# A change to a kernel

A Trainium2 kernel in raw Bass for eight cores. Each change is traced through the code before it is run; then its result is given, and at the end why.

## The inputs

From the reference program:

~~~python
kernel_name = 'mk_prb_d1_jaxref_2048_1448e3'
def setup_inputs(seed: int = 0):
    np.random.seed(seed)
    _w = jnp.asarray
    def _L0_attn_setup():
        import jax, jax.numpy as jnp
        import numpy as np
        B, T, D, S = (8, 4096, 2048, 64)
        key = jax.random.key(seed)
        ks = jax.random.split(key, 7)
        sd_in = 1.0 / np.sqrt(D)
        sd_s = 1.0 / np.sqrt(S)
        x = jax.random.normal(ks[0], (B, T, D), jnp.float32)
        Wa = jax.random.uniform(ks[1], (S, D), jnp.float32, -sd_in, sd_in)
        ba = jax.random.uniform(ks[2], (S,), jnp.float32, -sd_in, sd_in)
        Wb = jax.random.uniform(ks[3], (S, D), jnp.float32, -sd_in, sd_in)
        bb = jax.random.uniform(ks[4], (S,), jnp.float32, -sd_in, sd_in)
        Wout = jax.random.uniform(ks[5], (D, S), jnp.float32, -sd_s, sd_s)
        bout = jax.random.uniform(ks[6], (D,), jnp.float32, -sd_s, sd_s)
        return {'x': x, 'Wa': Wa, 'ba': ba, 'Wb': Wb, 'bb': bb, 'Wout': Wout, 'bout': bout}
    _L0_attn_in = _L0_attn_setup()
    def _L0_ffn_setup():
        import jax, jax.numpy as jnp
        import numpy as np
        B, S, D_IN, D_OUT = (4, 2048, 2048, 2048)
        EPS = 1e-10
        key = jax.random.key(seed)
        kx, kw, kb = jax.random.split(key, 3)
        x = jax.random.normal(kx, (B, S, D_IN), dtype=jnp.float32)
        weight = jax.random.normal(kw, (D_OUT, D_IN), dtype=jnp.float32) * 0.02
        bias = jax.random.normal(kb, (D_OUT,), dtype=jnp.float32) * 0.02
        return {'x': x, 'weight': weight, 'bias': bias}
    _L0_ffn_in = _L0_ffn_setup()
    _d = {
        "L0_attn_x": _L0_attn_in["x"],
        "L0_attn_Wa": _L0_attn_in["Wa"],
        "L0_attn_ba": _L0_attn_in["ba"],
        "L0_attn_Wb": _L0_attn_in["Wb"],
        "L0_attn_bb": _L0_attn_in["bb"],
        "L0_attn_Wout": _L0_attn_in["Wout"],
        "L0_attn_bout": _L0_attn_in["bout"],
        "L0_ffn_weight": _L0_ffn_in["weight"],
        "L0_ffn_bias": _L0_ffn_in["bias"],
    }
    _x0 = _d["L0_attn_x"]
    _d["L0_attn_x"] = jax.random.normal(jax.random.fold_in(jax.random.key(seed), 1), (8, 4096, 2048), dtype=_x0.dtype)
    del _x0
    return _d
~~~

## The kernel

This version passes the check below. Parts that the changes do not touch are left out, as marked.

~~~python
import numpy as np
from contextlib import ExitStack
import concourse.bass as bass
import concourse.mybir as mybir
from concourse.bass_utils import run_bass_kernel_spmd
F32 = mybir.dt.float32
BF16 = mybir.dt.bfloat16
F16 = mybir.dt.float16
F8 = mybir.dt.float8e4
I32 = mybir.dt.int32
I16 = mybir.dt.int16
AF = mybir.ActivationFunctionType
OP = mybir.AluOpType
AX = mybir.AxisListType
T, D, S = 4096, 2048, 64
TT = 128
NT = T // TT
NCH = D // 128
NQ = 4
QW = D // NQ
NBANK = 6
# ... lines 22 to 28 stand in the diff
EPS_LN = 1e-5
ABS_ACT = [c for c in range(NCH - 1) if c % 2 == 0]
ABS_DVE = [c for c in range(NCH - 1) if c % 2 == 1]
N_AA = len(ABS_ACT) + 2
N_AD = len(ABS_DVE) + 2
RND_DVE = [0, 4, 8, 12, 15]
RND_ACT = [c for c in range(NCH) if c not in RND_DVE]
PIECES = [(0, HD), (HD, D)]
NPC = len(PIECES)
PLAIN = ([(1, 2)] + [(0, q) for q in range(NQ)] + [(1, 0), (1, 1), (1, 3)]
         + [(2, q) for q in range(NQ)] + [(3, 2), (3, 3), (3, 0), (3, 1)])
# ... lines 40 to 70 stand in the diff
def normed(t, half):
    return POS[t] + 1 if t < TURNED else TURNED + 2 * (POS[t] - TURNED) + half + 1
def build():
    nc = bass.Bass("TRN2", target_bir_lowering=False)
    x_d = nc.dram_tensor("x", [T, D], F32, kind="ExternalInput").ap()
    wt_d = nc.dram_tensor("wt", [D - 128, D], F32, kind="ExternalInput").ap()
    wl_d = nc.dram_tensor("wl", [2 * 128, HD], F32, kind="ExternalInput").ap()
    wab_d = nc.dram_tensor("wab", [128, NCH * 128], F32, kind="ExternalInput").ap()
    bab_d = nc.dram_tensor("bab", [128, 1], F32, kind="ExternalInput").ap()
    wo_d = nc.dram_tensor("wo", [S, D], F32, kind="ExternalInput").ap()
    bo_d = nc.dram_tensor("bo", [1, D], F32, kind="ExternalInput").ap()
    bi_d = nc.dram_tensor("bi", [1, D], F32, kind="ExternalInput").ap()
    idn_d = nc.dram_tensor("idn", [128, 128], F16, kind="ExternalInput").ap()
    y_d = nc.dram_tensor("y", [T, D], F32, kind="ExternalOutput").ap()
    with ExitStack() as est:
        e = est.enter_context
        def sb(name, shape, dt):
            return e(nc.sbuf_tensor(name, shape, dt))
        def sem(name):
            return e(nc.semaphore(name))
# ... lines 91 to 97 stand in the diff
        wo1 = sb("wo1", [128, QW], BF16)
        sa = sb("sa", [64, 2 * TT], F32)
        sb0 = sb("sb0", [64, 2 * TT], F32)
        hs = sb("hs", [64, 2 * TT], F32)
        h_in = sb("h_in", [64, 1], F32)
        bab = sb("bab_s", [128, 1], F32)
        sidn = sb("sidn", [128, 128], F16)
        ones = sb("ones", [128, 128], F32)
        acc = sb("acc", [128, N_AA + N_AD + 1], F32)
        scl = sb("scl", [128, 1], F32)
        inv = sb("inv", [128, 1], F32)
        ninv = sb("ninv", [128, 1], F32)
# ... lines 110 to 122 left out
        s_x = [sem(f"s_x{i}") for i in range(NSX)]
        s_st = [sem(f"s_st{i}") for i in range(NSX)]
        s_w = [sem(f"s_w{c}") for c in range(NCH)]
        s_wl = sem("s_wl")
        s_idn = sem("s_idn")
        s_bab = sem("s_bab")
        s_bo = sem("s_bo")
        s_bi = sem("s_bi")
        s_wabl = sem("s_wabl")
        s_wol = sem("s_wol")
        s_wo2 = sem("s_wo2")
        s_brow = sem("s_brow")
        s_ms = sem("s_ms")
        s_aa = sem("s_aa")
        s_ad = sem("s_ad")
        s_sum = sem("s_sum")
        s_inv = sem("s_inv")
        s_hrow = sem("s_hrow")
# ... lines 141 to 147 stand in the diff
        s_mv = sem("s_mv")
        s_stats = sem("s_stats")
        s_xnb = sem("s_xnb")
        s_tr = sem("s_tr")
        s_xnT = sem("s_xnT")
        s_dt = [sem(f"s_dt{h}") for h in range(2)]
        s_ab = sem("s_ab")
        s_tanh = sem("s_tanh")
        s_scan = sem("s_scan")
        s_hsb = sem("s_hsb")
        s_unit = sem("s_unit")
        s_ev = sem("s_ev")
        s_v = sem("s_v")
        block = e(nc.Block())
        ptr = pt[:, :].bitcast(F16)
        def wslot(c):
            return wbuf[:, c * D:(c + 1) * D]
        wh = wbuf[:, :].bitcast(F16)
        def wpart(c, lo, hi):
            return wh[:, 2 * D * c + lo:2 * D * c + hi]
# ... lines 168 to 175 stand in the diff
            return wpair(slot, lo, lo + QW // 2).bitcast(F8) if n == 2 else \
                wpart(slot, lo, lo + QW // 2).bitcast(F8)
        def sin(i):
            return wpart(HC + i - 1, QW, HD)
        wint = xnT[:, 3 * D:4 * D].bitcast(I16)
# ... lines 181 to 187 stand in the diff
            if b == NBANK:
                return pt[:, :]
            return pu[:, b * QW:(b + 1) * QW]
        def sfac(n, i):
            c = {1: 0, 2: 1, 3: 2, 4: 3 + n % 2}[i]
            return wpart(c, HD, D)
# ... lines 194 to 238 stand in the diff
        TAILB = 3
        @block.sync
        def _(sync):
# ... lines 242 to 255 stand in the diff
                        out=xT(t, half * HD, (half + 1) * HD).rearrange(
                            "p (c w) -> p c w", c=HC),
                        in_=xnb[:, half, :]).then_inc(s_dt[half], 16)
            load(0)
            load(1)
            for c in range(NCH - 1):
# ... lines 262 to 264 left out
            c = NCH - 1
            sync.dma_start(out=wbuf[:, c * D:c * D + HD],
                           in_=wl_d[0:128, :]).then_inc(s_w[c], 16)
            sync.dma_start(out=wbuf[:, c * D + HD:(c + 1) * D],
                           in_=wl_d[128:256, :]).then_inc(s_wl, 16)
            sync.wait_ge(s_w[c], 16)
            sync.wait_ge(s_wl, 16)
            load(2)
            load(3)
# ... lines 274 to 285 stand in the diff
            for p in range(2, NP):
                m = p + 2
                a, b = 2 * p, 2 * p + 1
# ... lines 289 to 308 stand in the diff
                    if p + 1 < NP:
                        store(a, HD, D, done(p, "R"))
                    else:
                        store(a, HD, HD + QW, done(p, "R", 0))
                        store(a, HD + QW, HD + QW + QW // 2, done(p, "R"))
                        store(a, HD + QW + QW // 2, D, done(p, "R") + 1)
            for i in range(NSX):
                tiles = len(range(i, NT, NSX))
                more = 32 if i == (NT - 2) % NSX else 0
                sync.wait_ge(s_st[i], 32 * tiles + more)
        @block.scalar
        def _(scalar):
            scalar.dma_start(out=sidn[:, :], in_=idn_d[:, :]).then_inc(s_idn, 16)
            scalar.dma_start(out=xs(4)[64:65, :], in_=bo_d[:, :]).then_inc(s_bo, 16)
            scalar.dma_start(out=xs(5)[64:65, :], in_=bi_d[:, :]).then_inc(s_bi, 16)
            def norm(t):
                scalar.wait_ge(s_stats, POS[t] + 1 if t >= TURNED or t in (2, 3) else
                               t // 2 * 2 + 2)
                if t == 3:
                    scalar.wait_ge(s_tern, NCH + NPC - 1)
                elif 4 <= t < TURNED:
                    scalar.wait_ge(s_unit, last_use(t - 4))
                i = t % 4
                if t < TURNED:
                    scalar.activation(xT(t), xs(t), AF.Identity, bias=nmr[:, i:i + 1],
# ... lines 334 to 345 stand in the diff
                scalar.wait_ge(s_xnb, normed(t, 1))
                i = t % 4
                scalar.activation(xs(t), xs(t), AF.Identity, bias=nmr[:, i:i + 1],
                                  scale=p1r[:, i:i + 1]).then_inc(s_v, 1)
            def evict_T(t, half):
                scalar.wait_ge(s_tr, 2 * POS[t] + half + 1)
                scalar.copy(xT(t, half * HD, (half + 1) * HD), ptr
                            ).then_inc(s_xnT, 1)
            def gates(n):
# ... lines 355 to 357 left out
                scalar.activation(sa[:, :], pab[0:64, 0:2 * TT], AF.Tanh,
                                  bias=bab[0:64, :])
                scalar.activation(sb0[:, :], pab[64:128, 0:2 * TT], AF.Tanh,
# ... lines 361 to 369 stand in the diff
                                      AF.Identity, bias=0.0, scale=inv[0:64, :])
                    scalar.activation(hD[64:128, i * TT:(i + 1) * TT], hs[:, TT:2 * TT],
                                      AF.Identity, bias=0.0, scale=ninv[0:64, :])
                    half = slice(64 * i, 64 * (i + 1))
                    scalar.activation(hD[half, 2 * TT:3 * TT], hs[:, 0:TT], AF.Identity,
                                      bias=0.0, scale=(inv, ninv)[i][0:64, :])
                scalar.activation(hA[0:64, 2 * i * TT:2 * (i + 1) * TT], hs[:, :],
                                  AF.Identity, bias=0.0, scale=inv[0:64, :]
                                  ).then_inc(s_hsb, 1)
            def absum(c, i, lo, hi):
                scalar.wait_ge(s_w[c], 16)
                if hi > HD and lo > 0:
# ... lines 382 to 438 left out
        def _(vector):
# ... lines 440 to 442 left out
            def stats(t):
                vector.wait_ge(s_x[t % NSX], 16 * (t // NSX + 1))
                lo = (t % 2) * 24
                for q in range(4):
                    vector.bn_stats(bst[:, lo + 6 * q:lo + 6 * q + 6],
                                    xs(t, 512 * q, 512 * (q + 1)))
                vector.drain()
                i = 2 * (t % 4)
                vector.bn_aggr(mv[:, i:i + 2], bst[:, lo:lo + 24]).then_inc(s_mv, 1)
            def scan(n):
                vector.wait_ge(s_tanh, n + 1)
                if n >= 1:
                    vector.wait_ge(s_hsb, n)
                vector.tensor_tensor_scan(hs[:, :], sa[:, :], sb0[:, :], h_in[:, 0:1],
                                          OP.mult, OP.add).then_inc(s_scan, 1)
                vector.drain()
                vector.tensor_copy(h_in[:, 0:1], hs[:, 2 * TT - 1:2 * TT])
            def add_to(out, b):
                vector.scalar_tensor_tensor(out, bank(b), scl[:, :], out,
                                            OP.mult, OP.add).then_inc(s_ev, 1)
            def plain(u):
                t, q = PLAIN[u]
                vector.wait_ge(s_v, POS[t] + 1)
                vector.wait_ge(s_unit, u + 1)
                add_to(xs(t, q * QW, (q + 1) * QW), PBANK[u])
            def take(p, k):
                t, lo = target(p, k)
                b = unit_bank(p, k)
                vector.wait_ge(s_v, POS[t] + 1)
# ... lines 472 to 474 left out
                vector.wait_ge(s_unit, unit_no(p, k))
                add_to(xs(t, lo, lo + QW), b)
                if tail(p, k):
                    vector.wait_ge(s_ev, unit_no(p, k))
                    vector.wait_ge(s_unit, unit_no(p, k) + 1)
                    out = xs(t, lo + QW // 2, lo + QW)
                    vector.scalar_tensor_tensor(
                        out, bank(TAILB)[:, QW // 2:QW], scl[:, :], out,
                        OP.mult, OP.add).then_inc(s_ev, 1)
            def absum(c, i, lo, hi):
# ... lines 485 to 487 left out
                vector.tensor_reduce(acc[:, N_AA + i:N_AA + i + 1],
                                     wbuf[:, c * D + lo:c * D + hi], axis=AX.X,
                                     op=OP.add, apply_absolute_value=True
                                     ).then_inc(s_ad, 1)
            def ternary(c):
                of = wint if c in RND_DVE else wslot(c).bitcast(I16)[:, 0:D]
                if c in RND_DVE:
                    vector.wait_ge(s_rnv, RND_DVE.index(c) + NPC)
                else:
                    vector.wait_ge(s_rnd, RND_ACT.index(c) + 1)
                vector.tensor_scalar(wpart(c, 0, D), of, -1.0, 1.0,
                                     OP.max, OP.min).then_inc(s_tern, 1)
            def rounded(c):
# ... lines 501 to 537 stand in the diff
                a, b = 2 * n, 2 * n + 1
                if n < TURNED // 2:
                    vector.wait_ge(s_xnT, 4 * n + 4)
                else:
                    for half in range(2):
                        vector.wait_ge(s_dt[half], 16 * (2 * n + 2 - TURNED))
                vector.tensor_tensor(sfac(n, 1), xT(b, 0, HD), xT(b, HD, D), OP.add
                                     ).then_inc(s_S, 1)
                vector.tensor_tensor(sfac(n, 3), xT(a, 0, HD), xT(b, 0, HD), OP.subtract
                                     ).then_inc(s_S, 1)
            def s2(n):
                vector.wait_ge(s_S, 4 * (n - 2) + 2)
                vector.tensor_tensor(sfac(n, 2), sfac(n, 1), xT(2 * n, 0, HD),
                                     OP.subtract).then_inc(s_S, 1)
            def s4(n):
                vector.wait_ge(s_S, 4 * (n - 2) + 3)
                vector.tensor_tensor(sfac(n, 4), xT(2 * n, HD, D), sfac(n, 2),
                                     OP.subtract).then_inc(s_S, 1)
# ... lines 556 to 559 left out
            vector.tensor_tensor(wocv[64:65, :], xs(4)[64:65, :], xs(5)[64:65, :],
                                 OP.add).then_inc(s_brow, 1)
# ... lines 562 to 570 left out
            for i, (lo, hi) in enumerate(PIECES):
                vector.tensor_scalar(wint[:, lo:hi], wslot(0)[:, lo:hi],
                                     inv[:, :], None, OP.mult).then_inc(s_rnv, 1)
                vector.wait_ge(s_rnv, i + 1)
                vector.tensor_scalar(wpart(0, lo, hi), wint[:, lo:hi],
                                     -1.0, 1.0, OP.max, OP.min).then_inc(s_tern, 1)
            for c in range(NCH):
                if c > 0:
                    ternary(c)
                if c == 5:
                    stats(2)
                elif c == 8:
                    stats(3)
                elif c == 13:
                    scan(0)
                elif c == 9:
                    vector.tensor_scalar(ninv[:, :], inv[:, :], -1.0, None, OP.mult
                                         ).then_inc(s_inv, 1)
                if c + 2 in RND_DVE:
                    rounded(c + 2)
            stats(4)
            stats(5)
# ... lines 593 to 600 stand in the diff
            plain(8)
            plain(9)
            stats(ORD[6])
            t3(4)
# ... lines 605 to 619 stand in the diff
            plain(15)
            scan(2)
            for p in range(2, NP):
# ... lines 623 to 663 stand in the diff
            used = {}
            def turn(t, half):
                if half == 0:
                    tensor.wait_ge(s_xnb, POS[t] + 1)
                if POS[t] > 0 or half > 0:
                    tensor.wait_ge(s_xnT, 2 * POS[t] + half)
                if t == 2 and half == 0:
                    tensor.wait_ge(s_ev, 1)
                for c in range(8):
                    lo = half * HD + 128 * c
                    ins = tensor.transpose(ptr[:, 128 * c:128 * (c + 1)],
                                           xT(t, lo, lo + 128), sidn[:, :])
                ins.then_inc(s_tr, 1)
            def gate(n):
                if n < TURNED // 2:
                    tensor.wait_ge(s_xnT, 4 * n + 4)
                else:
                    for half in range(2):
                        tensor.wait_ge(s_dt[half], 16 * (2 * n + 2 - TURNED))
# ... lines 683 to 702 left out
            def plain_mix(u):
                t, q = PLAIN[u]
                tensor.wait_ge(s_hsb, t // 2 + 1)
                tensor.matmul(bank(PBANK[u]), hA[:, (t % 4) * TT:(t % 4 + 1) * TT],
                              wocv[:, q * QW:(q + 1) * QW], start=False, stop=True
                              ).then_inc(s_unit, 1)
            def plain(u):
                plain_part(u, 0, NCH)
                plain_mix(u)
            def products(p, lname, rname, h, out, lo, hi, start):
                for c in range(QC if rname[0] in "bt" else HC):
                    ins = tensor.matmul(out[:, lo:hi], left(p, lname, c),
                                        right(rname, c, h)[:, lo:hi],
                                        start=(start and c == 0), stop=False,
                                        skip_group_check=True)
# ... lines 718 to 728 stand in the diff
                else:
                    if p == 2:
                        tensor.wait_ge(s_wo2, 64)
                    at = i if kind == "hd" else 2
                    lhs = hD[:, at * TT:(at + 1) * TT]
                    rhs = wo2[:, h * QW + lo:h * QW + hi] if kind == "hd" else \
                        wo1[:, lo:hi]
                return tensor.matmul(out[:, lo:hi], lhs, rhs, start=False, stop=True,
                                     skip_group_check=True)
            def unit(p, k):
                name, h = units(p)[k]
                lname, rname, kind, _, _ = (INNER if name in INNER else OUTER)[name]
                b = unit_bank(p, k)
# ... lines 742 to 757 stand in the diff
                        products(p, lname, rname, h, bank(at), lo, lo + QW // 2,
                                 at == TAILB)
                        state(p, kind, h, bank(at), lo, lo + QW // 2
                              ).then_inc(s_unit, 1)
                    return
                ins = products(p, lname, rname, h, bank(b), 0, QW, fresh)
                if kind is not None:
                    ins = state(p, kind, h, bank(b), 0, QW)
                ins.then_inc(s_unit, 1)
            tensor.wait_ge(s_idn, 16)
            turn(0, 0)
# ... lines 769 to 777 left out
            tensor.wait_ge(s_w[NCH - 2], 16)
            busy(5)
            tensor.wait_ge(s_w[NCH - 1], 16)
# ... lines 781 to 788 left out
            for c in range(NCH):
                if c == 0:
                    tensor.wait_ge(s_tern, 1)
                    for u in (1, 2, 5, 6):
                        plain_part(u, 0, 1)
                    tensor.wait_ge(s_tern, 2)
                    for u in (3, 4, 0):
                        plain_part(u, 0, 1)
                else:
                    tensor.wait_ge(s_tern, c + NPC)
# ... lines 799 to 822 left out
            turn(4, 0)
            plain(11)
            turn(4, 1)
            plain(12)
            turn(5, 0)
            plain(13)
            turn(5, 1)
            plain(14)
            gate(2)
            plain(15)
            for p in range(2, NP):
# ... lines 834 to 840 stand in the diff
            g.memset(magic[:, :], MAGIC)
            g.memset(two_i[:, :], 2)
            def chain(first, last):
                k = last - first + 1
                i = first % 4
                both = mv[:, 2 * i:2 * (i + k)].rearrange("p (t s) -> p s t", s=2)
                r = yr[:, i:i + k]
                u, m, h = uu[:, 0:k], msq[:, 0:k], shi[:, 0:k]
                g.wait_ge(s_mv, POS[last] + 1)
                if last >= 4:
                    g.wait_ge(s_xnb, normed(last - 4, 1))
                    g.wait_ge(s_v, POS[last - 4] + 1)
                g.drain()
                g.tensor_scalar(u, both[:, 1, :], EPS_LN, None, OP.add)
                g.drain()
                g.tensor_tensor(h, u.bitcast(I32), two_i[:, 0:k], OP.divide)
                g.drain()
                g.tensor_tensor(r.bitcast(I32), magic[:, 0:k], h, OP.subtract)
                g.tensor_scalar(u, u, -0.5, None, OP.mult)
                cols = [slice(c, c + 1) for c in range(k)]
                for _i in range(3):
                    g.drain()
                    for c in cols:
                        g.tensor_scalar(m[:, c], r[:, c], r[:, c], u[:, c],
                                        OP.mult, OP.mult)
                    g.drain()
                    for c in cols:
                        g.tensor_scalar(r[:, c], m[:, c], 1.5, r[:, c],
                                        OP.add, OP.mult)
                g.drain()
                for c in cols:
                    g.tensor_scalar(nmr[:, i + c.start:i + c.stop], both[:, 0, c], -1.0,
# ... lines 873 to 878 stand in the diff
            g.dma_start(out=bab[:, :], in_=bab_d[:, :]).then_inc(s_bab, 16)
            g.dma_start(out=wocv[0:64, :], in_=wo_d[:, :]).then_inc(s_wol, 16)
            g.wait_ge(s_inv, 1)
            for i in range(4):
# ... lines 883 to 915 stand in the diff
           L0_attn_Wout, L0_attn_bout, L0_ffn_weight, L0_ffn_bias):
    f32 = np.float32
    x = np.ascontiguousarray(np.asarray(L0_attn_x, dtype=f32))
    wab = np.concatenate([np.asarray(L0_attn_Wa, dtype=f32),
                          np.asarray(L0_attn_Wb, dtype=f32)], axis=0)
    wab = np.ascontiguousarray(wab.reshape(128, NCH, 128).transpose(2, 1, 0)
                               ).reshape(128, NCH * 128)
# ... lines 923 to 939 left out
    return out.astype(np.float32, copy=False)
~~~

## The check

Each version is built for the chip and then run in the instruction-level simulator with its race detector on. The run must end, and the outputs must be finite and agree with the reference within bounds. A version can fail by a data race, a semaphore race, a deadlock, NaN or inf, wrong values, a read of memory that it has not written, or a refusal by the build. The simulator fills memory that was never written with NaN and refuses most reads of bytes that still belong to an earlier tile. The race detector takes semaphore waits and drains, with what follows from them, as order. Queue order serves between TensorE's matmuls and transposes, except in the row-tile case below; on another engine it does not order a compute instruction's write after an earlier compute instruction's read, whatever the distance. It also counts as data races, when nothing orders them, two engines on one PSUM bank and 32-partition quadrant, reads included; two matmuls from different row tiles of one tiling mode into one bank and quadrant; and two Pool instructions in which different Q7 cores both read or both write the same 16 partitions, the cores being counted from each operand's start partition. A wait on an engine's compute instruction covers its earlier compute instructions. Most reads of SBUF or PSUM bytes last written under another tensor's name are refused, padding included.

## Change 1, to the kernel above

~~~diff
--- before.py
+++ after.py
@@ -22,7 +22,8 @@
 NP = NT // 2
 HD = D // 2
 HC = NCH // 2
-NSX = 6
+NSX = 8
+NSB = 6
 MAGIC = 0x5F3759DF
 INV_WN = 1.0 / (D * D)
 EPS_W = 1e-10
@@ -40,31 +41,40 @@
 NPL = len(PLAIN)
 NFIRST = 7
 PBANK = [6] + [i % NBANK for i in range(NPL - 1)]
-OUTER = {"P1": ("A11", "B11", None, 0, 0), "V3": ("S3", "T3", None, 1, 1),
-         "U2": ("S2", "T2", None, 1, 0), "U1": ("S1", "T1", "hb_r", 1, 1),
-         "W": ("A22", "T4", "hb_l", 1, 0), "R": ("S4", "B22", "hd", 0, 1)}
+OUTER = {"P1": ("A11", "B11", None, 0, 0), "Z": ("A12", "B21", "ha_l", 0, 0),
+         "V3": ("S3", "T3", None, 1, 1), "U2": ("S2", "T2", None, 1, 0),
+         "U1": ("S1", "T1", "hb_r", 1, 1), "W": ("A22", "T4", "hb_l", 1, 0),
+         "R": ("S4", "B22", "hd", 0, 1)}
 INNER = {"zP": ("E1", "b11", None, 0, 0), "zZ": ("E2", "b21", "e_0", 0, 0),
          "z3": ("s3", "t3", None, 1, 1), "z2": ("s2", "t2", None, 1, 0),
          "z4": ("F2", "t4", "o_0", 1, 0), "z1": ("s1", "t1", "o_1", 1, 1),
          "zR": ("s4", "b22", "d_1", 0, 1)}
 INNER_BANK = {"zP": 6, "z2": 6, "z1": 6, "zR": 6, "zZ": 4, "z3": 5, "z4": 5}
-EVEN = [("P1", 0), ("P1", 1), ("zP", 0), ("V3", 0), ("V3", 1), ("zZ", 0), ("U2", 0),
-        ("U2", 1), ("z3", 0), ("z2", 0), ("U1", 0), ("U1", 1), ("z4", 0), ("W", 0),
-        ("W", 1), ("z1", 0), ("R", 0), ("R", 1), ("zR", 0)]
-ODD = [("P1", 0), ("P1", 1), ("V3", 0), ("V3", 1), ("U2", 0), ("U2", 1), ("W", 0),
-       ("W", 1), ("U1", 0), ("U1", 1), ("R", 0), ("R", 1)]
+def halves(*names):
+    return [(name, h) for name in names for h in range(1 if name[0] == "z" else 2)]
+FIRST = 4
+ALONE = halves("P1", "Z", "U2", "V3", "U1", "W", "R")
+EVEN = halves("P1", "V3", "zP", "W", "zZ", "U2", "z3", "U1", "z2", "R", "z4")
+ODD = halves("P1", "V3", "z1", "W", "zR", "U2", "U1", "R")
 QC = HC // 2
 def units(p):
+    if p < FIRST:
+        return ALONE
     return EVEN if p % 2 == 0 else ODD
+START = {p: NPL + sum(len(units(q)) for q in range(2, p)) for p in range(2, NP + 1)}
 def unit_no(p, k):
-    return NPL + (len(EVEN) + len(ODD)) * (p // 2 - 1) + (p % 2) * len(EVEN) + k + 1
+    return START[p] + k + 1
 def done(p, name, h=1):
     return unit_no(p, units(p).index((name, h)))
 def last_use(t):
     if t < 4:
         return 1 + max(i for i, (tt, _) in enumerate(PLAIN) if tt == t)
     p = t // 2
-    return done(p, "W" if t % 2 or p % 2 == 0 else "P1")
+    if t % 2:
+        return done(p, "W")
+    if p < FIRST:
+        return done(p, "Z")
+    return done(p, "P1") if p % 2 else done(p, "zZ", 0)
 ORD = list(range(8)) + [t for n in range(4, NP) for t in (2 * n + 1, 2 * n)]
 POS = {t: i for i, t in enumerate(ORD)}
 TURNED = 6
@@ -91,7 +101,7 @@
         wbuf = sb("wbuf", [128, NCH * D], F32)
         wab = sb("wab_s", [128, NCH * 128], BF16)
         wocv = sb("wocv", [65, D], BF16)
-        sx = sb("sx", [128, NSX * D], F32)
+        sx = sb("sx", [128, NSB * D], F32)
         xnT = sb("xnT", [128, 4 * D], F16)
         hA = sb("hA", [65, 4 * TT], BF16)
         hD = sb("hD", [128, 3 * TT], BF16)
@@ -141,7 +151,7 @@
         s_rnd = sem("s_rnd")
         s_rnv = sem("s_rnv")
         s_tern = sem("s_tern")
-        s_T = sem("s_T")
+        s_T = {i: sem(f"s_T{i}") for i in (1, 2, 3, 4)}
         s_S = sem("s_S")
         s_t = sem("s_t")
         s_s = sem("s_s")
@@ -168,8 +178,9 @@
         def wpair(c, lo, hi):
             return wh[:, 2 * D * c:2 * D * (c + 2)].rearrange(
                 "p (c w) -> p c w", c=2)[:, :, lo:hi]
-        def t4f(c):
-            return wpart(HC + c, D + HD, D + HD + QW).bitcast(F8)
+        def tout(i, c):
+            lo = D + (QW if i == 2 else HD if i == 4 else 0)
+            return wpart(c + (HC if i == 4 else 0), lo, lo + QW).bitcast(F8)
         def tin(i, c, n=1):
             slot = HC + c + (0 if i in (1, 3) else QC)
             lo = D + HD + QW + (0 if i in (1, 2) else QW // 2)
@@ -181,7 +192,19 @@
         wo2 = wpart(5, HD, D).bitcast(BF16)
         xnb = wpair(6, HD, D)
         def xs(t, lo=0, hi=D):
-            return sx[:, (t % NSX) * D + lo:(t % NSX) * D + hi]
+            i = t % NSX
+            if i < NSB:
+                return sx[:, i * D + lo:i * D + hi]
+            c, at = (i - NSB) * NQ + lo // QW, lo % QW + D - QW
+            if hi - lo <= QW:
+                return wbuf[:, c * D + at:c * D + at + hi - lo]
+            n = (hi - lo) // QW
+            return wbuf[:, c * D:(c + n) * D].rearrange("p (q w) -> p q w", w=D
+                                                        )[:, :, D - QW:D]
+        def like(ap, t, lo, hi):
+            if t % NSX < NSB or hi - lo <= QW:
+                return ap
+            return ap.rearrange("p (q w) -> p q w", w=QW)
         def xT(t, lo=0, hi=D):
             return xnT[:, (t % 4) * D + lo:(t % 4) * D + hi]
         def bank(b):
@@ -194,45 +217,47 @@
         def left(p, name, c):
             if name == "A11":
                 return xT(2 * p, 128 * c, 128 * (c + 1))
+            if name == "A12":
+                return xT(2 * p, HD + 128 * c, HD + 128 * (c + 1))
             if name == "A22":
                 return xT(2 * p + 1, HD + 128 * c, HD + 128 * (c + 1))
             if name[0] in "EF":
                 lo = HD + (QW if name[1] == "2" else 0) + 128 * c
-                return xT(2 * p if name[0] == "E" else 2 * p + 2, lo, lo + 128)
+                return xT(4 * (p // 2) + (0 if name[0] == "E" else 2), lo, lo + 128)
             if name[0] == "s":
                 return sin(int(name[1]))[:, 128 * c:128 * (c + 1)]
             return sfac(p, int(name[1]))[:, 128 * c:128 * (c + 1)]
         def right(name, c, h):
-            if name == "T4":
-                return t4f(c)[:, h * QW:(h + 1) * QW]
+            if name in ("T1", "T2", "T4"):
+                return tout(int(name[1]), c)[:, h * QW:(h + 1) * QW]
             if name[0] == "t":
                 return tin(int(name[1]), c)
             if name[0] == "b":
                 return wpart(HC + c + (QC if name[1] == "2" else 0),
                              QW if name[2] == "2" else 0, HD if name[2] == "2" else QW)
-            slot, lo = {"B11": (0, 0), "B22": (HC, HD), "T1": (0, D),
-                        "T2": (0, D + HD), "T3": (HC, D)}[name]
+            slot, lo = {"B11": (0, 0), "B21": (HC, 0), "B22": (HC, HD),
+                        "T3": (HC, D)}[name]
             return wpart(slot + c, lo + h * QW, lo + (h + 1) * QW)
         def unit_bank(p, k):
             name, h = units(p)[k]
             if name in INNER:
                 return INNER_BANK[name]
+            if name == "Z":
+                return (4, 0)[p % 2] + h
             return 2 + h if name in ("V3", "W") else (0, 4)[p % 2] + h
         def target(p, k):
             name, h = units(p)[k]
             if name in INNER:
                 odd, q = INNER[name][3:]
-                return 2 * (p + odd), q * QW
+                return 2 * (p // 2 * 2 + odd), q * QW
             tile, half = OUTER[name][3:]
             return 2 * p + tile, half * HD + h * QW
         def before(p, k):
-            new = range(unit_no(p // 2 * 2, 0), unit_no(p, k))
-            mine = [n for n in new if target(*whose(n)) == target(p, k)]
+            here = [(p, j) for j in range(k)]
+            if p >= FIRST and p % 2:
+                here = [(p - 1, j) for j in range(len(EVEN))] + here
+            mine = [unit_no(*u) for u in here if target(*u) == target(p, k)]
             return mine[-1] if mine else None
-        def whose(n):
-            q, k = divmod(n - NPL - 1, len(EVEN) + len(ODD))
-            odd = k >= len(EVEN)
-            return 2 * q + 2 + odd, k - len(EVEN) * odd
         LAST = len(ODD) - 1
         def tail(p, k):
             return p == NP - 1 and k == LAST
@@ -242,14 +267,17 @@
             def load(t):
                 if t >= NSX:
                     sync.wait_ge(s_st[t % NSX], 32 * (t // NSX))
-                sync.dma_start(out=xs(t), in_=x_d[TT * t:TT * (t + 1), :]
+                sync.dma_start(out=xs(t), in_=like(x_d[TT * t:TT * (t + 1), :], t, 0, D)
                                ).then_inc(s_x[t % NSX], 16)
             def store(t, lo, hi, evicted, inc=16):
                 sync.wait_ge(s_ev, evicted)
-                sync.dma_start(out=y_d[TT * t:TT * (t + 1), lo:hi], in_=xs(t, lo, hi)
+                sync.dma_start(out=like(y_d[TT * t:TT * (t + 1), lo:hi], t, lo, hi),
+                               in_=xs(t, lo, hi)
                                ).then_inc(s_st[t % NSX], 16)
             def turn(t):
                 sync.wait_ge(s_unit, last_use(t - 4))
+                if t % 2 == 0 and t - 4 >= 2 * FIRST and t % 4 == 0:
+                    sync.wait_ge(s_s, 4 * ((t - 4) // 4 - FIRST // 2 + 1))
                 for half in range(2):
                     sync.wait_ge(s_xnb, normed(t, half))
                     sync.dma_start_transpose(
@@ -274,12 +302,12 @@
             sync.wait_ge(s_brow, 1)
             load(4)
             load(5)
+            sync.wait_ge(s_tern, HC - 1 + NPC)
+            load(6)
+            load(7)
             for t in range(4):
                 store(t, 0, HD, last_use(t))
                 store(t, HD, D, last_use(t))
-                if t == 1:
-                    load(6)
-                    load(7)
                 if t == 2:
                     turn(6)
             turn(7)
@@ -289,20 +317,27 @@
                 if m < NP:
                     load(2 * m + 1)
                     load(2 * m)
-                if p % 2 == 0:
+                if p < FIRST:
+                    store(a, 0, HD, done(p, "Z"))
                     store(b, HD, D, done(p, "U1"))
+                    turn(2 * m + 1)
+                    store(b, 0, HD, done(p, "W"))
+                    turn(2 * m)
+                    store(a, HD, D, done(p, "R"))
+                elif p % 2 == 0:
                     if m < NP:
                         turn(2 * m + 1)
-                    store(b, 0, HD, done(p, "W"))
+                    store(b, 0, HD, done(p, "U2"))
+                    store(b, HD, D, done(p, "U1"))
                     if m < NP:
                         turn(2 * m)
                     store(a, HD, D, done(p, "R"))
-                    store(a, 0, HD, done(p, "zR", 0))
                 else:
                     store(a, 0, HD, done(p, "P1"))
+                    store(a - 2, 0, HD, done(p, "zR", 0))
                     if m < NP:
                         turn(2 * m + 1)
-                    store(b, 0, HD, done(p, "W"))
+                    store(b, 0, HD, done(p, "U2"))
                     store(b, HD, D, done(p, "U1"))
                     if m < NP:
                         turn(2 * m)
@@ -334,12 +369,14 @@
                                       scale=yr[:, i:i + 1]).then_inc(s_xnb, 1)
                     return
                 if POS[t] == TURNED:
-                    scalar.wait_ge(s_T, 8)
+                    scalar.wait_ge(s_T[1], HC)
+                    scalar.wait_ge(s_T[3], HC // 2)
                     scalar.wait_ge(s_unit, 14)
                 for half in range(2):
                     if POS[t] > TURNED:
                         scalar.wait_ge(s_dt[half], 16 * (POS[t] - TURNED))
-                    scalar.activation(xnb[:, half, :], xs(t, half * HD, (half + 1) * HD),
+                    scalar.activation(like(xnb[:, half, :], t, 0, HD),
+                                      xs(t, half * HD, (half + 1) * HD),
                                       AF.Identity, bias=nmr[:, i:i + 1],
                                       scale=yr[:, i:i + 1]).then_inc(s_xnb, 1)
             def resid(t):
@@ -361,9 +398,12 @@
                                   bias=bab[64:128, :]).then_inc(s_tanh, 1)
             def states(n):
                 scalar.wait_ge(s_scan, n + 1)
-                if n >= 2:
-                    scalar.wait_ge(s_unit, 8 * (n - 1) if n < 4 else
-                                   unit_no(n - 1, 0) - 1)
+                if 2 <= n < 4:
+                    scalar.wait_ge(s_unit, 8 * (n - 1))
+                elif n > FIRST and n % 2 == 0:
+                    scalar.wait_ge(s_unit, done(n - 1, "zR", 0))
+                elif n >= 4:
+                    scalar.wait_ge(s_unit, START[n - 1])
                 i = n % 2
                 if n >= 2:
                     scalar.activation(hD[0:64, i * TT:(i + 1) * TT], hs[:, 0:TT],
@@ -501,37 +541,31 @@
                 vector.wait_ge(s_tern, RND_DVE[RND_DVE.index(c) - 1] + NPC)
                 vector.tensor_scalar(wint, wslot(c), inv[:, :], None,
                                      OP.mult).then_inc(s_rnv, 1)
-            def t1(c):
-                vector.tensor_tensor(wpair(c, D, D + HD), wpair(c, HD, D),
-                                     wpair(c, 0, HD), OP.subtract).then_inc(s_T, 1)
             def t3(c):
                 vector.tensor_tensor(wpair(HC + c, D, D + HD), wpair(HC + c, HD, D),
-                                     wpair(c, HD, D), OP.subtract).then_inc(s_T, 1)
-            def t2(c):
-                vector.tensor_tensor(wpair(c, D + HD, 2 * D), wpair(HC + c, D, D + HD),
-                                     wpair(c, 0, HD), OP.add).then_inc(s_T, 1)
+                                     wpair(c, HD, D), OP.subtract).then_inc(s_T[3], 1)
             def t4(c):
-                vector.tensor_tensor(t4f(c), wpart(HC + c, 0, HD),
-                                     wpart(c, D + HD, 2 * D), OP.subtract,
-                                     saturate=False).then_inc(s_T, 1)
+                vector.wait_ge(s_T[2], c + 1)
+                vector.tensor_tensor(tout(4, c), wpart(HC + c, 0, HD), tout(2, c),
+                                     OP.subtract, saturate=False).then_inc(s_T[4], 1)
             def z13(p):
                 e, f = xT(2 * p, HD, D), xT(2 * p + 2, HD, D)
                 for half in range(2):
                     if 2 * p + 2 >= TURNED:
                         vector.wait_ge(s_dt[half], 16 * (2 * p + 4 - TURNED))
-                if p == 2:
+                if p == FIRST:
                     vector.wait_ge(s_t, 8)
-                    vector.wait_ge(s_T, 16)
+                    vector.wait_ge(s_T[4], HC)
                 vector.tensor_tensor(sin(3), e[:, 0:QW], f[:, 0:QW], OP.subtract
                                      ).then_inc(s_s, 1)
                 vector.tensor_tensor(sin(1), f[:, 0:QW], f[:, QW:HD], OP.add
                                      ).then_inc(s_s, 1)
             def z2(p):
-                vector.wait_ge(s_s, 4 * (p // 2 - 1) + 2)
+                vector.wait_ge(s_s, 4 * (p // 2 - FIRST // 2) + 2)
                 vector.tensor_tensor(sin(2), sin(1), xT(2 * p, HD, HD + QW), OP.subtract
                                      ).then_inc(s_s, 1)
             def z4(p):
-                vector.wait_ge(s_s, 4 * (p // 2 - 1) + 3)
+                vector.wait_ge(s_s, 4 * (p // 2 - FIRST // 2) + 3)
                 vector.tensor_tensor(sin(4), xT(2 * p, HD + QW, D), sin(2), OP.subtract
                                      ).then_inc(s_s, 1)
             def s13(n):
@@ -593,8 +627,6 @@
             for u in range(NFIRST):
                 plain(u)
             plain(7)
-            for c in range(0, HC, 2):
-                t1(c)
             scan(1)
             t3(0)
             t3(2)
@@ -605,15 +637,10 @@
             t3(6)
             plain(10)
             stats(ORD[7])
-            plain(11)
-            vector.wait_ge(s_T, 8)
-            t2(0)
-            t2(2)
-            plain(12)
-            plain(13)
-            t2(4)
-            t2(6)
-            plain(14)
+            for u in range(11, 15):
+                plain(u)
+            vector.wait_ge(s_T[1], HC)
+            vector.wait_ge(s_T[3], HC // 2)
             s13(2)
             s2(2)
             s4(2)
@@ -623,41 +650,46 @@
                 n, m = p + 1, p + 2
                 for k, (name, h) in enumerate(units(p)):
                     take(p, k)
-                    if p % 2 == 0:
-                        if p == 2 and k in (2, 3, 4, 6):
-                            vector.wait_ge(s_T, 12)
-                            c = 2 * (2, 3, 4, 6).index(k)
-                            t4(c)
-                            t4(c + 1)
-                        if k == 4:
+                    if p < FIRST:
+                        if p == 2 and k in (0, 1, 2, 3):
+                            t4(2 * k)
+                            t4(2 * k + 1)
+                        if k == 5:
+                            stats(2 * m + 1)
+                        elif k == 7:
+                            stats(2 * m)
+                        elif k == 8:
+                            scan(n)
+                        elif k == 9:
+                            s13(n)
+                        elif k == 10:
+                            s2(n)
+                        elif k == 11:
+                            s4(n)
+                        continue
+                    if (name, h) == ("V3", 1):
+                        if m < NP:
+                            stats(2 * m + 1)
+                        if p % 2 == 0:
                             z13(p)
-                        elif k == 5:
+                    elif (name, h) == ("W", 0):
+                        if p % 2 == 0:
                             z2(p)
-                        elif k == 6:
                             z4(p)
-                        elif k == 7:
+                    elif (name, h) == ("W", 1):
+                        if n < NP:
                             scan(n)
-                        elif k == 8 and m < NP:
-                            stats(2 * m + 1)
-                        elif k == 10 and m < NP:
+                    elif name in ("zZ", "zR"):
+                        if m < NP:
                             stats(2 * m)
-                        elif k == 11:
+                    elif (name, h) == ("U1", 1):
+                        if n < NP:
                             s13(n)
-                        elif k == 13:
+                    elif name == "z2" or (name, h) == ("R", 0) and p % 2:
+                        if n < NP:
                             s2(n)
-                        elif k == 15:
-                            s4(n)
-                    else:
-                        if k == 5 and m < NP:
-                            stats(2 * m + 1)
-                        elif k == 7 and m < NP:
-                            stats(2 * m)
-                        elif k == 8 and n < NP:
-                            scan(n)
-                        elif k == 9 and n < NP:
-                            s13(n)
-                        elif k == 10 and n < NP:
-                            s2(n)
+                    elif (name, h) == ("R", 1):
+                        if n < NP:
                             s4(n)
         @block.tensor
         def _(tensor):
@@ -718,11 +750,14 @@
                 return ins
             def state(p, kind, h, out, lo, hi):
                 i = p % 2
-                col = {"hb_l": h * QW, "hb_r": HD + h * QW, "e_0": 0, "o_0": 0,
+                col = {"hb_l": h * QW, "hb_r": HD + h * QW, "ha_l": h * QW,
+                       "e_0": 0, "o_0": 0,
                        "o_1": QW}
-                tile = {"hb_l": 2 * i + 1, "hb_r": 2 * i + 1, "e_0": 0, "o_0": 2,
+                tile = {"hb_l": 2 * i + 1, "hb_r": 2 * i + 1, "ha_l": 2 * i,
+                        "e_0": 0, "o_0": 2,
                         "o_1": 2}
-                tensor.wait_ge(s_hsb, p + 2 if kind[0] in "od" else p + 1)
+                tensor.wait_ge(s_hsb, p // 2 * 2 + 2 if kind in ("o_0", "o_1", "d_1")
+                               else p + 1)
                 if kind in col:
                     lhs = hA[:, tile[kind] * TT:(tile[kind] + 1) * TT]
                     rhs = wocv[:, col[kind] + lo:col[kind] + hi]
@@ -742,16 +777,16 @@
                 tensor.wait_ge(s_ev, used[b])
                 used[b] = unit_no(p, k)
                 if p == 2 and rname[0] == "T":
-                    tensor.wait_ge(s_T, {"1": 4, "3": 8, "2": 12, "4": 20}[rname[1]])
-                if p == 2 and rname[0] == "t":
+                    tensor.wait_ge(s_T[int(rname[1])], HC // 2 if rname == "T3" else HC)
+                if p == FIRST and rname[0] == "t":
                     tensor.wait_ge(s_t, 8)
                 if lname[0] == "S":
                     tensor.wait_ge(s_S, 4 * (p - 2) + {"1": 1, "3": 2, "2": 3, "4": 4
                                                        }[lname[1]])
                 elif lname[0] == "s":
-                    tensor.wait_ge(s_s, 4 * (p // 2 - 1) + int({"3": 1, "1": 2, "2": 3,
+                    tensor.wait_ge(s_s, 4 * (p // 2 - FIRST // 2) + int({"3": 1, "1": 2, "2": 3,
                                                                "4": 4}[lname[1]]))
-                fresh = name in ("P1", "V3", "zP", "zZ", "z3")
+                fresh = name in ("P1", "Z", "V3", "zP", "zZ", "z3")
                 if tail(p, k):
                     tensor.wait_ge(s_ev, used[TAILB])
                     for lo, at in ((0, b), (QW // 2, TAILB)):
@@ -834,7 +869,7 @@
                 n = p + 1
                 for k in range(len(units(p))):
                     unit(p, k)
-                    if n < NP and k == (5 if p % 2 == 0 else 6):
+                    if n < NP and k == (6 if p < FIRST else 3):
                         gate(n)
         @block.gpsimd
         def _(g):
@@ -873,6 +908,18 @@
                                     r[:, c], OP.mult, OP.mult)
                 g.tensor_scalar(p1r[:, i:i + k], r, 1.0, None, OP.add)
                 g.drain().then_inc(s_stats, k)
+            def t1(c):
+                g.wait_ge(s_tern, c + NPC)
+                g.tensor_tensor(tout(1, c), wpart(c, HD, D), wpart(c, 0, HD),
+                                OP.subtract, saturate=False).then_inc(s_T[1], 1)
+            def t2(c):
+                g.wait_ge(s_tern, HC + c + NPC)
+                g.wait_ge(s_T[1], c + 1)
+                g.tensor_tensor(tout(2, c), wpart(HC + c, HD, D), tout(1, c),
+                                OP.subtract, saturate=False).then_inc(s_T[2], 1)
+            def tsub(i, c, x, y):
+                g.tensor_tensor(tin(i, c, 2), x, y, OP.subtract, saturate=False
+                                ).then_inc(s_t, 1)
             chain(0, 1)
             g.wait_ge(s_wl, 16)
             g.dma_start(out=wab[:, :], in_=wab_d[:, :]).then_inc(s_wabl, 16)
@@ -883,33 +930,49 @@
                 g.tensor_scalar(hA[64:65, i * TT:(i + 1) * TT], ones[64:65, :],
                                 inv[64:65, :], 1.0 / INV_WN, OP.mult, OP.mult)
             g.drain().then_inc(s_hrow, 1)
+            t1(0)
+            t1(1)
+            t1(2)
             chain(2, 2)
+            t1(3)
+            t1(4)
             chain(3, 3)
+            t1(5)
+            t1(6)
+            t1(7)
+            t2(0)
+            t2(1)
             chain(4, 5)
-            for t in ORD[TURNED:TURNED + 2]:
-                chain(t, t)
-            def tsub(i, c, x, y):
-                g.tensor_tensor(tin(i, c, 2), x, y, OP.subtract, saturate=False
-                                ).then_inc(s_t, 1)
-            for c in range(0, QC, 2):
-                if c == 0:
-                    g.wait_ge(s_tern, NCH + NPC - 1)
-                b11, b12 = wpair(HC + c, 0, QW), wpair(HC + c, QW, HD)
-                b21, b22 = wpair(HC + QC + c, 0, QW), wpair(HC + QC + c, QW, HD)
-                tsub(1, c, b12, b11)
-                tsub(3, c, b22, b12)
-                g.wait_ge(s_t, 4 * (c // 2) + 1)
-                tsub(2, c, b22, tin(1, c, 2))
-                g.wait_ge(s_t, 4 * (c // 2) + 3)
-                tsub(4, c, b21, tin(2, c, 2))
+            t2(2)
+            t2(3)
+            t2(4)
+            chain(ORD[6], ORD[6])
+            t2(5)
+            t2(6)
+            chain(ORD[7], ORD[7])
+            t2(7)
             g.wait_ge(s_unit, 14)
-            g.wait_ge(s_T, 8)
+            g.wait_ge(s_T[1], HC)
+            g.wait_ge(s_T[3], HC // 2)
             g.dma_start(out=wo2[0:64, :], in_=wo_d[:, HD:D]).then_inc(s_wo2, 16)
             g.dma_start(out=wo2[64:128, :], in_=wo_d[:, HD:D]).then_inc(s_wo2, 16)
             g.dma_start(out=wo1[0:64, :], in_=wo_d[:, QW:HD]).then_inc(s_wo2, 16)
             g.dma_start(out=wo1[64:128, :], in_=wo_d[:, QW:HD]).then_inc(s_wo2, 16)
             for t in ORD[TURNED + 2:]:
                 chain(t, t)
+                c = 2 * (POS[t] - TURNED - 2)
+                if c < QC:
+                    if c == 0:
+                        g.wait_ge(s_T[4], HC)
+                    b11, b12 = wpair(HC + c, 0, QW), wpair(HC + c, QW, HD)
+                    b21, b22 = (wpair(HC + QC + c, 0, QW),
+                                wpair(HC + QC + c, QW, HD))
+                    tsub(1, c, b12, b11)
+                    tsub(3, c, b22, b12)
+                    g.wait_ge(s_t, 4 * (c // 2) + 1)
+                    tsub(2, c, b22, tin(1, c, 2))
+                    g.wait_ge(s_t, 4 * (c // 2) + 3)
+                    tsub(4, c, b21, tin(2, c, 2))
     return nc
 _CACHE = {}
 def kernel(L0_attn_x, L0_attn_Wa, L0_attn_ba, L0_attn_Wb, L0_attn_bb,
~~~

### Trace

1. The hunks, in order.
 - NSX 6→8 with NSB=6: x slots 6 and 7 move into `wbuf`. `s_x` and `s_st` grow to 8 each.
 - Unit tables: "Z" is added, `FIRST = 4`, `START` is new, and `unit_no`, `last_use` are rewritten.
 - `sx` is sized by NSB. `s_T` becomes four semaphores.
 - `t4f` becomes `tout`. `xs` gains a strided form, and `like` is new.
 - `left`, `right`, `unit_bank`, `target`, `before` change.
 - Sync: loads 6 and 7 move early; stores and `turn` change.
 - Scalar: `norm` waits on `s_T[1]`, `s_T[3]`; the `states` waits change.
 - Vector: t1 and t2 go, t4 waits `s_T[2]`, and the unit loop is rearranged.
 - Tensor: `state`, the `s_T` waits, `fresh`, the gate position.
 - Pool: t1 and t2 on Pool in fp8, tsub moved after chains.

2. Layout of a `wbuf` chunk c, in F16 columns (4096 per chunk). The ternary weight is at 0..2047. For c<8, `tout(1,c)` is lo=2048, QW=512 F16 columns, which as F8 is 1024 elements = HD. `tout(2,c)` is 2560..3071. For chunks 8..15, T3 is F16 at 2048..3071 and `tout(4,c)` is 3072..3583. `tin` is at D+HD+QW = 3584..4095 of chunks HC... . `xs(6)` uses chunks 0..3, F32 columns D-QW = 1536..2047, which is F16 3072..4095; `xs(7)` uses chunks 4..7. `wpart(c,HD,D)` is F16 1024..2047, so nothing overlaps for c<8. Are `sfac`, `wo2` and `xnb` hit? `sfac` uses 1024..2047 of chunks 0..4, `wo2` chunk 5, `xnb` chunks 6 and 7. These are the b12 weights, needed by t1, t3 and the plain units; T2 does not read them. Disjoint from `xs`.

3. Load 6 writes F32 1536..2047 of chunks 0..3, load 7 of 4..7. Sync waits `s_tern >= HC-1+NPC` = 9. Increments: two for chunk 0, then one per chunk, so 9 means chunks 0..7 are done. Ternary reads `wint` or `wslot(c).bitcast(I16)[:,0:D]`, columns 0..2047 of I16. Raw fp32 of chunk c is read by rounding on ACT or DVE, before ternary c through `s_rnd` and `s_rnv`. `absum` reads precede `inv`. TensorE reads the ternary part only. `s_x` for slots 6 and 7 reaches 16 per load. Closed.

4. The view: `xs(6)` whole has lo=0, n=4, c=0, shape [128,4,512]. Half 1 has lo=1024: c=2, n=2. Slot 7: c=4+. `resid` uses equal in and out shapes. For `norm` with t≥TURNED, `like(xnb[:,half,:],t,0,HD)` gives [128,2,512] against the same. The later `xs` slots 6, 7 also serve t=14,15,... . In `norm`, t<TURNED uses slots 0..5 only. `stats` reads 512-wide pieces, n=1 path. `add_to` takes QW pieces. The tail: p=15, R on a=30, slot 30%8=6, lo=HD+512: `xs(t, lo+256, lo+512)` has lo=1792, c=3, at=256+1536; fits. The tail stores of 512 and 256 width fit too. DMA of `y_d[...]` rearranged by 512 matches. Final waits: slot i, tiles=4, 32 each; `more` 32 for i=30%8=6. Tile 30 stores: half 0, then three pieces: 16+48=64, so 32 extra. Correct.

5. `load(t)` for t>=8 waits `s_st[t%8] >= 32*(t//8)`. Loads 2m+1, 2m at p run m=p+2: at p=2 tiles 9, 8. Slots 1 and 0 are stored earlier. At p=4, tiles 13 and 12 load into slots 5 and 4, stored at p=2. At p=5: tiles 15, 14 need tiles 7, 6 stored at p=3. At p=6: 17, 16 need 9, 8; tile 8's half 0 is stored by `store(a-2,...)` at p=5. Good; without eight slots this would block.

6. Unit order for the z units. EVEN has P1,P1,V3,V3,zP,W,W,zZ,U2,U2,z3,U1,U1,z2,R,R,z4: 17. ODD: P1,P1,V3,V3,z1,W,W,zR,U2,U2,U1,U1,R,R: 14. `tail`: LAST=13, p=15. Quarter-product targets: zP odd 0 q0, zZ q0, so both on one target; z3 q1, odd 1; z2 odd 1 q0; z4 q0 odd 1; z1 q1 odd 1; zR q1 odd 0. Here `target` gives tile 2(p//2*2+odd): tiles 2p and 2p+2, the a tiles. z1 and zR at odd p still map to 2(p-1)+2 and 2(p-1). OK. Odd p P1 targets its own tile 0 half 0; do the z units at p+1 give half 0 of tile a of both? Then P1 at odd p, bank pair 4,5, is an accumulating chain base.

7. Do banks chain correctly under accumulation? INNER_BANK: zP 6, z2 6, z1 6, zR 6; zZ 4; z3, z4 5. Winograd: zP+zZ gives tile q0 with zZ in bank 4 fresh. z2 adds onto zP in 6, z1 onto that, zR onto that. z4 adds onto z3+? Bank 5 holds z3; z4 target is odd q0 while z3 is odd q1. Old passing order: zP, zZ, z3, z2, z4, z1, zR, so bank 5 received z3 then z4 with bank 6 z2 in between; here z3, z2, z4 stays in order. Between them, do OUTER units use 4 or 5? For even p, P1 is in 0+h and V3, W in 2+h; U2, U1, R in 0+h. Odd p: 4+h for P1. So bank 4, 5 are free at even p.

8. OUTER chain, even p: bank 0: P1, U2, U1, R; bank 2: V3, W. Old order P1, V3, U2, U1, W, R. In the formula, U2=P1+S2T2 goes to odd half 0; U1 accumulates +S1T1, odd half 1; R goes to even half 1. V3 to odd half 1, W to odd half 0. New order has W before U2: bank 2 is V3 then W, evicted separately; target odd half 0 gets W then U2. Old U2 then W. Stored sums commute; store for b half 0 now waits `done(p,"U2")`, the later one. b half 1 waits U1, a half 1 waits R. Is V3's bank sum meant for W and R? `V3` target 1,1: U3 part; W reads bank V3+W into half 0: U2+V3+W. Same. Consistent.

9. ALONE for p=2,3: P1, Z, U2, V3, U1, W, R. Banks p=2: P1 in 0,1; Z in 4,5 fresh. p=3: P1 in 4,5; Z in 0,1 fresh, V3 2,3. Since Z is A12·B21 with target even half 0, P1 also targets it; both are evicted. Z uses `ha_l`, tile 2i, the even tile's state. `done(p,"Z")` store. For p=3, U2 returns to bank 4+h on P1. Good. p=2 after plain units: banks guarded by `used[b]`.

10. `states(n)` writes hA tiles of parity n%2 and hD. For n=4: `elif n>FIRST` fails, so waits START[3], all p=2 units: hA tiles 0,1. hD column i=0 and column 2 rows 0..63: p=2,3 do R with hd at column i. Column 2 serves zR ("d_1"), from p=5 on. n=5: START[4]. hA tiles 2,3 used by p=3: done. n=6: waits zR at p=5, since e_0 and o_* read hA tiles 0 and 2 and d_1 column 2. n=6 writes tiles 0,1, hD column 0: used p=4, covered. z1 at p=5 precedes. n=7: START[6] is all p=5 units. Does this deadlock? z4, "o_0" at p=4 wants `s_hsb >= 6`, states(5), which waits START[4] and scan(5), issued at p=4 after ("W",1) take. z4 is last in EVEN, so scan 5 precedes. gate(5) comes at k=3 of p=4. z4's F2 operand is xT of tile 2p+2 =10, present then. Closed.

11. Vector order for n: at p=4, z13 runs at V3,1 and waits `s_dt[half] >= 16*(2p+4-6)` = 96, i.e. tiles through position 11 (six turns), tiles 6..11. Turns 10 and 11 are issued by Sync at p=3 (m=5): turn(11) waits last_use(7)=done(3,"W"), and turn(10) waits last_use(6)=done(3,"Z"). No p=4 dependency in them except stores: Sync at p=3 reaches store(b,HD) on U1, then turn(11), store on W, turn(10). The xnb norms need chain 11, 10: Pool runs ORD[8..]: 9, 8, 11, 10. For c==0 Pool waits `s_T[4] >= 8`, made at p=2, k=0..3. Stats 11 is at p=3 k=5. Fine.

12. Is chain's `s_t` wait closed against z13? z13 at FIRST waits `s_t >= 8`: c = 0 after chain 9, c = 2 after chain 8: both early. The `chain(last>=4)` waits `s_xnb` of last-4.

13. Pool t1 in step with `s_tern`: t1(2) waits 4, then chain(2,2) needs stats(2), after ternary 5. t1(4) waits 6, chain(3,3) needs stats(3) after ternary 8. ACT `norm(3)` itself waits `s_tern` 17. t1 reads `wpart(c,HD,D)`, writes `tout(1,c)` F16 2048..2559. Does anyone still use that area? It is the upper half of the raw fp32 chunk, read before ternary c. t2(0) waits 10, `s_T[1]` 1. `chain(4,5)` waits `s_xnb` normed(1,1). Then t2 writes 2560..3071. Values: T2 = b22-T1, T4 = b21-T2, integers up to 4, exact in fp8. T2 = B22-B12+B11 matches old.

14. Do t3 and t2 conflict? t3 writes chunks 8.., reads b12 and b22; t2 reads b22. `sfac` overwrites b12 in chunks 0..4 after `s_T[1]` 8 and `s_T[3]` 4 in Vector, `norm` POS 6 and the Pool DMA; unit 14 also covers TensorE. The t3(c) pairs need `s_tern` on their own engine. t3 reads chunks done by DVE itself: chunk 8+c ternary is earlier on DVE, with the plain waits on `s_unit` following TensorE's `s_tern` waits. Closed.

15. `turn(t)` overwriting xT of tile t-4: for t%4==0, t-4>=8, waits `s_s >= 4*((t-4)//4-1)`: t=12 gives 4*(2-2+1)=4: z units of p=4 read xT(8). The xT(2p+2)=10 tile is overwritten by turn(14), waiting last_use(10) = done(5,"P1"). F2 by z4 at p=4 is earlier. z13 reads of e and f, covered? s13(5), z13 on tile 10: done before V3... `s_s` 4 was waited by turn(12), which Sync issues before turn(14). For last_use(8)=done(4,"zZ"): E1, E2, P1 precede. s13(4), s2, s4 read xT(8) on DVE: units with S4 are at R, after zZ. Does turn(12) wait for s4(4)? s4(4) is issued at p=3 k=11, before z13, and `s_s` 4 covers earlier DVE instructions. For odd turn(13): last_use(9)=done(4,"W"); reads of xT(9) by s13(4) at p=3, through S3 at V3 wait. For turn(14): s4(5) reads xT(10,HD,D). s4(5) is issued at p=4 ("R",1), after z4. done(5,"P1") is a TensorE increment; does TensorE's P1 of p=5 follow s4(5)? turn(14) at p=5 comes after store(a,0,HD,done(5,"P1")), which waits `s_ev` for p=5's P1 eviction, on DVE after s4(5). Sync also waits further evictions there. Closed.

16. At p=2,3, turn(8) waits last_use(4)=done(2,"Z"); s4(2) and s2(2) read xT(4) earlier than the p=2 takes, and Sync waited R-side evictions: store on Z (`s_ev`). Covered. turn(10): s4(3) reads xT(6), issued at p=2 k=11; stores at p=3 on Z eviction come later. Closed.

17. `sfac(n,1..3)` reuse: s13(3) at p=2 k=9 overwrites S1 and S3 after take of U1,1 (k=9), where V3 and U1 are consumed. s2 at k=10 after U2; but `s4` uses alternating slots. For even p: s13 after U1,1, s2 after z2, s4 at R,1. Good. `sin` for p=6 z13 at V3 after p=5's zR: z1 is p=5 k=4. Good.

18. The riskiest new access is the x tile inside `wbuf`, closed by `s_tern >= HC-1+NPC`, with Pool fp8 t1 and t2 next, closed by `s_T`. No printed line opens a fault; the left-out lines around `take` bound confidence. The forecast is a pass.

Verdict before the run: it passes the check (chance of passing: 70 in 100).

### Result

The version failed with a data race.

~~~text
RaceCondition: Single-core race (core 0)
WRITE(sx) without proper synchronization with prior op READ(sx) that updates s_st2 to 48, but this WRITE only waited on s_st2 >= 32. The prior op is SDMA packets on HWDGE queue of SP (qSPDynamicHW) engines 0,1,2,3,4,5,6,7,8,9,10,11,12,13,14,15 (#68 on engine 0).
Prior Instruction I-171 :  SP DMACopy out=[dt.float32@y_set+2621440:[[2048, 128], [1, 1024]]] in=[dt.float32@sx_set+4096:[[12288, 128], [1, 1024]]] queue=qSPDynamicHW mode=Copy oob_is_err=True cce_op=AluOpType.bypass single_packet=False ant_dge_precooked=True  update:S[s_st2]+=16
Current Instruction I-1324 : DVE TensorScalarPtr out=[dt.float32@sx_set+4608:[[12288, 128], [1, 512]]] in=[dt.float32@pt_set:[[512, 128], [1, 512]], dt.float32@scl_set:[[1, 128], [1, 1]], dt.float32@sx_set+4608:[[12288, 128], [1, 512]]] op0=AluOpType.mult reverse0=False op1=AluOpType.add reverse1=False apply_transpose=False is_tensor_scalar_addr=False is_scalar_tensor_tensor=True is_tensor_tensor_scan=False negate_second_output=False  update:S[s_ev]++1
~~~

## Trying a fix

The prior read stores y from 2621440 = 1280 * 2048, columns 0 to 1023 of tile 10, out of slot 2; it raises s_st2 to 48. The DVE write at sx 4608 = 2 * 2048 + 512 is quarter 1 of that same tile, added from pt, bank 6: unit z1 of p = 5, since `target` gives 2 * (4 + 1) = 10 and q = 1. Its wait for 32 covers only tile 2's stores. Sync stores half 0 at `done(p, "P1")`, correct while z1 stood in EVEN. Change 1's ODD line moves z1 behind P1 and V3, leaving the store too early. The store has to wait for z1's eviction, the last into that half. Waiting there keeps the new unit order. The same line serves every odd p from 5; the other printed stores name their last unit.

~~~diff
--- before.py
+++ after.py
@@ -334,5 +334,5 @@
                     store(a, HD, D, done(p, "R"))
                 else:
-                    store(a, 0, HD, done(p, "P1"))
+                    store(a, 0, HD, done(p, "z1", 0))
                     store(a - 2, 0, HD, done(p, "zR", 0))
                     if m < NP:
~~~

The eviction count of z1 covers P1 and the z units of the even p before it, so no add to half 0 follows its store. No deadlock is added: the next Sync line already waits for zR, which comes after z1, before any turn. Store counts and space stay the same. The risk left is a second fault hidden behind this one, in the rearranged unit loop, the tiles in wbuf or the Pool subtractions, where left-out waits matter. Chance of passing: 77 in 100.

The patched version passed the check.

The pass confirms that the store, held until `z1` is evicted, removes the reported race and that no second fault hid behind it in the simulator; the patched version was not run on a chip. The patch cures the fault. It gives up the overlap of this store with the `V3` and `z1` evictions; the unit order of the change stays.

## Why change 1 failed

A store must wait for the last add into the columns it reads, or for a later one, because a wait for an eviction covers nothing issued after it. Before the change `z1` ran at the preceding even p, so its count lay below that of `P1` and the unedited store line was safe. A chip can be harmed: nothing orders the read after the add, no later store rewrites those columns, and a store that runs early loses the `z1` term.

The trace in hindsight. Step 6 went wrong. It listed `ODD` with `z1` at fifth place and found that "z1 and zR at odd p still map to 2(p-1)+2 and 2(p-1)", the first of which, for `z1`, is the tile `a` of that odd p. It then closed with "OK" and left its own question about later z units open. No step compared this target with the store's wait.

Step 15 quoted `store(a,0,HD,done(5,"P1"))` as an ordering aid for `turn(14)`, which it is, without asking whether `P1` was still the last add into that half. Step 8 checked the store waits for odd half 0, odd half 1 and even half 1 only, and only for the outer units. Listing the units that target tile 10, half 0 in order (`z3`, `z2` and `z4` at p = 4, then `P1` at k = 0 and 1, then `z1` at k = 4) against `done(5, "P1")` would have shown the early read.

Step 18's "No printed line opens a fault" is false: the two unit tables, `target` and the store line are all printed. Step 16's "R-side evictions" is a slip without effect: Sync issues the store on `R` after `turn(8)`, and the earlier store on `Z`, which the step also names, gives the order. The trace named no fault at all.

To carry over. When a change reorders units that add into one output tile, recompute for each store the last unit whose `target` falls in the stored columns, and compare it with the count that the store waits for, including waits the diff leaves unedited.
